# Set-up and engine balance of the masked-decay adjacency kernel: PSUM placement for the support rounds, evacuation of the transposed totals, middle-part split, and fused column count

A Trainium2 kernel in raw Bass, reviewed for correctness before it was run.

## The reference

~~~python
import numpy as np
import jax
import jax.numpy as jnp
def _softmax(x, axis=-1):
    return jax.nn.softmax(x, axis=axis)
def _gelu(x):
    return jax.nn.gelu(x, approximate=True)
def _silu(x):
    return jax.nn.silu(x)
def _sigmoid(x):
    return jax.nn.sigmoid(x)
def _layernorm(x, axis=-1, eps=1e-05):
    m = jnp.mean(x, axis=axis, keepdims=True)
    v = jnp.var(x, axis=axis, keepdims=True)
    return (x - m) / jnp.sqrt(v + eps)
def _scatter_add(tgt, idx, src, axis=0):
    return tgt.at[idx].add(src)
def _segment_sum(src, seg, n):
    return jax.ops.segment_sum(src, seg, n)
kernel_name = 'mk_adj_preln_d1_adj_r2_474416'
def setup_inputs(seed: int=0):
    np.random.seed(seed)
    _w = jnp.asarray
    def _rec_inputs():
        import jax
        import jax.numpy as jnp
        _gk = jax.random.key(seed)
        x = -9.806e-05 + 1 * jax.random.normal(jax.random.fold_in(_gk, 1), (4096, 64), jnp.float32)
        _a = jax.random.bernoulli(jax.random.fold_in(_gk, 2), 0.00390625, (4096, 4096))
        _af = _a.astype(jnp.float32)
        adj = _af
        return (x, adj)
    x, adj = _rec_inputs()
    def _L0_gnn_setup():
        import jax, jax.numpy as jnp
        import numpy as np
        N, D_IN, D_OUT = (4096, 64, 64)
        MAX_NEIGH = 100
        DECAY = 0.5
        key = jax.random.key(seed)
        k1, k2, k3, k4 = jax.random.split(key, 4)
        stdv = 1.0 / np.sqrt(D_OUT)
        inputs = {'input': jax.random.normal(k1, (N, D_IN), dtype=jnp.float32), 'adj': jax.random.randint(k2, (N, N), 0, 2).astype(jnp.float32), 'weight': jax.random.uniform(k3, (D_IN, D_OUT), minval=-stdv, maxval=stdv, dtype=jnp.float32), 'bias': jax.random.uniform(k4, (D_OUT,), minval=-stdv, maxval=stdv, dtype=jnp.float32)}
        return inputs
    _L0_gnn_all = _L0_gnn_setup()
    _L0_gnn_in = {k: v for k, v in _L0_gnn_all.items() if k in ('weight', 'bias')}
    del _L0_gnn_all
    return {'x': x, 'adj': adj, 'L0_gnn_weight': _L0_gnn_in['weight'], 'L0_gnn_bias': _L0_gnn_in['bias']}
def reference(x, adj, L0_gnn_weight, L0_gnn_bias):
    import jax
    import jax.numpy as jnp
    def _L0_gnn_ref(input, adj, weight, bias):
        import jax, jax.numpy as jnp
        import numpy as np
        N, D_IN, D_OUT = (4096, 64, 64)
        MAX_NEIGH = 100
        DECAY = 0.5
        support = input @ weight
        mask = (adj != 0).astype(support.dtype)
        rank = jnp.cumsum(mask, axis=1)
        deg = rank[:, -1:]
        k = jnp.minimum(deg, float(MAX_NEIGH))
        pos = rank - (deg - k)
        w = mask * jnp.where(pos > 0, DECAY ** (k - pos), 0.0)
        out = w @ support + bias
        return out
    h = jnp.maximum(_layernorm(x, axis=-1), 0.0)
    x = x + _L0_gnn_ref(h, adj, L0_gnn_weight, L0_gnn_bias)
    return x
_drawn_inputs = setup_inputs
def setup_inputs(seed=0):
    import zlib
    import numpy as np
    out = dict(_drawn_inputs(seed))
    spreads = {}
    factors = {}
    for name, (base, spread) in spreads.items():
        noise = np.random.default_rng([zlib.crc32(name.encode()), seed]).standard_normal(out[name].shape)
        drawn = base * np.exp(spread * noise) if base else spread * noise
        out[name] = jnp.asarray(drawn.astype(out[name].dtype))
    for name, factor in factors.items():
        out[name] = (out[name] * factor).astype(out[name].dtype)
    return out
~~~

## The kernel before

This version passed the check below.

~~~python
import concourse.bass as bass
from concourse import mybir
from contextlib import ExitStack
def gnn_decay_kernel(nc, x, adj, weight, bias, out):
    fp32 = mybir.dt.float32
    bf16 = mybir.dt.bfloat16
    i16 = mybir.dt.int16
    ALU = mybir.AluOpType
    ACT = mybir.ActivationFunctionType
    AX = mybir.AxisListType
    N, D = x.shape
    P = 128
    T = N // P
    NT = N // P
    GT = 4
    NG = NT // GT
    NC = GT
    LAG = T // 2
    AHEAD = 5
    TURN = 8
    MAX_NEIGH = 100
    STEP = 128.0
    OWN = 128 * STEP
    FUSED = 8
    SCALE = 2.0 ** (127 - MAX_NEIGH)
    EPS = 1e-5
    LEVELS = T.bit_length() - 1
    RND = 4
    RT = T // RND
    ROUNDS = range(RND - 1, -1, -1)
    adj_t = adj.rearrange("(n q) j -> n q j", q=P)
    out_p = out.rearrange("(m k q) d -> m q k d", q=P, k=2)
    ctx = ExitStack()
    with ctx:
        def sb(name, shape, dt):
            return ctx.enter_context(nc.sbuf_tensor(name, shape, dt))
        def pb(name, shape, dt):
            return ctx.enter_context(nc.psum_tensor(name, shape, dt))
        def sem(name):
            return ctx.enter_context(nc.semaphore(name))
        adj_f = sb("adj_f", [P, GT, N], fp32)
        masks = sb("masks", [P, 2, GT, N], bf16)
        part_sums = [sb(f"part_sums{l}", [P, 2 * P, T >> (l + 1)], bf16) for l in range(LEVELS - 1)]
        totals = sb("totals", [P, 2, GT, P], bf16)
        totals_t = sb("totals_t", [P, 2, GT, P], bf16)
        w_t = sb("w_t", [P, NC, 2, P], bf16)
        support = sb("support", [P, T, 3, D], bf16)
        x_rows = sb("x_rows", [P, NT, D], fp32)
        xb = x_rows
        bias_b = sb("bias_b", [P, D], fp32)
        sum_a = sb("sum_a", [P, 2, D], fp32)
        sum_b = sb("sum_b", [P, 2, D], fp32)
        x_cols = sb("x_cols", [P, T, D], fp32)
        cen = sb("cen", [P, T, D], fp32)
        h = x_cols
        h_t = sb("h_t", [P, T // 2, P], fp32)
        rest = sb("rest", [P, T, D], fp32)
        sq = rest
        row_sum = sb("row_sum", [P, T], fp32)
        mean = sb("mean", [P, T], fp32)
        sq_sum = sb("sq_sum", [P, T], fp32)
        var_eps = sb("var_eps", [P, T], fp32)
        std, rough, newton_a, newton_b = (sb(n, [P, T], fp32) for n in ("std", "rough", "newton_a", "newton_b"))
        rstd = sb("rstd", [P, T], fp32)
        w2 = sb("w2", [P, P], fp32)
        ident_f = sb("ident_f", [P, P], fp32)
        ident = sb("ident", [P, P], bf16)
        diag_past = sb("diag_past", [P, P], bf16)
        behind = sb("behind", [P, P], bf16)
        ones = sb("ones", [P, P], bf16)
        offset = sb("offset", [P, P], bf16)
        chain = [pb(f"chain{c}", [P, 512], fp32) for c in range(NC)]
        acc = pb("acc", [P, 2, 2, 512], fp32)
        x_loaded = sem("x_loaded")
        rows_loaded = sem("rows_loaded")
        weight_loaded = sem("weight_loaded")
        adj_loaded = [sem(f"adj_loaded{k}") for k in range(GT)]
        zeroed = sem("zeroed")
        w2_zeroed = sem("w2_zeroed")
        consts_ready = sem("consts_ready")
        ln_step = sem("ln_step")
        sum_ready = sem("sum_ready")
        mean_ready = sem("mean_ready")
        cen_ready = sem("cen_ready")
        sq_ready = sem("sq_ready")
        std_ready = sem("std_ready")
        h_ready = sem("h_ready")
        h_turned = sem("h_turned")
        h_t_ready = sem("h_t_ready")
        support_ps_ready = sem("support_ps_ready")
        high_ready = sem("high_ready")
        rest_ready = sem("rest_ready")
        low_ready = sem("low_ready")
        middle_ready = sem("middle_ready")
        mask_ready = sem("mask_ready")
        halved = sem("halved")
        fused = sem("fused")
        totals_ready = sem("totals_ready")
        totals_turned = sem("totals_turned")
        totals_t_ready = sem("totals_t_ready")
        chain_ready = [sem(f"chain_ready{c}") for c in range(NC)]
        w_ready = [sem(f"w_ready{c}") for c in range(NC)]
        pair_ready = sem("pair_ready")
        low_added = sem("low_added")
        middle_added = sem("middle_added")
        rows_done = sem("rows_done")
        stored = sem("stored")
        block = ctx.enter_context(nc.Block())
        @block.sync
        def _(sp):
            sp.dma_start(x_cols[:, :, :], x.rearrange("(p t) d -> p t d", t=T)).then_inc(x_loaded, 16)
            for k in range(GT):
                sp.dma_start(adj_f[:, k, :], adj_t[k]).then_inc(adj_loaded[k], 16)
            with sp.Fori(1, NG) as g:
                for k in range(GT):
                    sp.wait_ge(mask_ready, GT * g + (k + 1 - GT))
                    sp.dma_start(adj_f[:, k, :], adj_t[GT * g + k]).then_inc(adj_loaded[k], 16)
            with sp.Fori(0, 2 * NG) as q:
                sp.wait_ge(rows_done, q + 2)
                sp.dma_start(out_p[q], xb[:, bass.ds(2 * q, 2), :]).then_inc(stored, 16)
            sp.wait_ge(stored, 16 * 2 * NG)
        @block.gpsimd
        def _(pool):
            nc.gpsimd.memset(w2[:, :], 0.0).then_inc(w2_zeroed, 1)
            nc.gpsimd.memset(ident_f[:, :], 0.0).then_inc(zeroed, 1)
            nc.gpsimd.memset(ident[:, :], 0.0).then_inc(zeroed, 1)
            nc.gpsimd.memset(diag_past[:, :], 0.0).then_inc(zeroed, 1)
            nc.gpsimd.memset(behind[:, :], -STEP / OWN).then_inc(zeroed, 1)
            nc.gpsimd.memset(ones[:, :], 1.0).then_inc(consts_ready, 1)
            nc.gpsimd.memset(offset[:, :], -(OWN - MAX_NEIGH * STEP) / P).then_inc(consts_ready, 1)
            pool.wait_ge(zeroed, 4)
            for m, value in ((ident_f, 1.0), (ident, 1.0), (diag_past, -(OWN + STEP) / OWN)):
                nc.gpsimd.affine_select(out=m[:, :], in_=m[:, :], compare_op=ALU.not_equal, fill=value, base=0,
                                        pattern=[[-1, P]], channel_multiplier=1).then_inc(consts_ready, 1)
            nc.gpsimd.affine_select(out=behind[:, :], in_=behind[:, :], compare_op=ALU.is_gt, fill=0.0, base=0,
                                    pattern=[[-1, P]], channel_multiplier=1).then_inc(consts_ready, 1)
            pool.wait_ge(mean_ready, 1)
            nc.gpsimd.tensor_tensor(cen[:, :, :], x_cols[:, :, :], mean[:, :].unsqueeze(2).to_broadcast([P, T, D]),
                                    ALU.subtract).then_inc(cen_ready, 1)
            pool.wait_ge(ln_step, 7)
            pool.wait_ge(cen_ready, 1)
            for r in ROUNDS:
                ts = slice(r * RT, (r + 1) * RT)
                nc.gpsimd.tensor_tensor(h[:, ts, :], cen[:, ts, :],
                                        rstd[:, ts].unsqueeze(2).to_broadcast([P, RT, D]),
                                        ALU.mult).then_inc(h_ready, 1)
            for n, r in enumerate(ROUNDS):
                ts = slice(r * RT, (r + 1) * RT)
                pool.wait_ge(middle_ready, n + 1)
                nc.gpsimd.tensor_tensor(support[:, ts, 2, :], rest[:, ts, :], support[:, ts, 1, :],
                                        ALU.subtract).then_inc(low_ready, 1)
            pool.wait_ge(rows_loaded, 32)
            nc.gpsimd.tensor_tensor(xb[:, :, :], x_rows[:, :, :],
                                    bias_b[:, :].unsqueeze(1).to_broadcast([P, NT, D]),
                                    ALU.add).then_inc(rows_done, 1)
        @block.scalar
        def _(act):
            act.wait_ge(w2_zeroed, 1)
            act.dma_start(w2[0:D, 0:D], weight).then_inc(weight_loaded, 16)
            act.dma_start(w2[D:2 * D, D:2 * D], weight).then_inc(weight_loaded, 16)
            act.dma_start(bias_b[:, :], bias.rearrange("(a d) -> a d", a=1).to_broadcast([P, D]))\
               .then_inc(rows_loaded, 16)
            act.wait_ge(cen_ready, 1)
            nc.scalar.activation(sq[:, :, :], cen[:, :, :], ACT.Square).then_inc(sq_ready, 1)
            act.wait_ge(ln_step, 2)
            nc.scalar.activation(std[:, :], var_eps[:, :], ACT.Sqrt).then_inc(std_ready, 1)
            def turn_h(n):
                r = ROUNDS[n]
                act.wait_ge(h_turned, n + 1)
                nc.scalar.activation(h_t[:, 4 * r:4 * r + 4, :],
                                     acc[:, 1, n % 2, :].rearrange("p (a b) -> p a b", a=4),
                                     ACT.Relu).then_inc(h_t_ready, 1)
            def high_part(n):
                r = ROUNDS[n]
                act.wait_ge(support_ps_ready, n + 1)
                nc.scalar.activation(support[:, r * RT:(r + 1) * RT, 0, :],
                                     chain[2 + n % 2][:, :].rearrange("p (t d) -> p t d", d=D),
                                     ACT.Copy, scale=SCALE).then_inc(high_ready, 1)
            def middle_part(n):
                ts = slice(ROUNDS[n] * RT, (ROUNDS[n] + 1) * RT)
                act.wait_ge(rest_ready, n + 1)
                nc.scalar.activation(support[:, ts, 1, :], rest[:, ts, :], ACT.Copy).then_inc(middle_ready, 1)
            for n in range(RND + 2):
                if n < RND:
                    turn_h(n)
                if 1 <= n <= RND:
                    high_part(n - 1)
                if n >= 2:
                    middle_part(n - 2)
                if n == RND - 1:
                    act.dma_start(x_rows[:, :, :], x.rearrange("(n q) d -> q n d", q=P)).then_inc(rows_loaded, 16)
            def weigh(c, n, slot):
                act.wait_ge(chain_ready[c], n + 1)
                nc.scalar.activation(w_t[:, c, slot, :].bitcast(i16), chain[c][:, :P],
                                     ACT.Relu).then_inc(w_ready[c], 1)
            STEPS = NG * T
            START = LAG + TURN
            for n in range(START):
                for c in range(NC):
                    if n >= LAG * (c // 2):
                        weigh(c, n - LAG * (c // 2), n % 2)
            with act.Fori(0, (STEPS - START) // TURN) as u:
                for n in range(TURN):
                    for c in range(NC):
                        weigh(c, TURN * u + (START + n - LAG * (c // 2)), n % 2)
            for n in range(STEPS, STEPS + LAG):
                for c in (2, 3):
                    weigh(c, n - LAG, n % 2)
        @block.vector
        def _(dve):
            dve.wait_ge(x_loaded, 16)
            nc.vector.reduce_sum(row_sum[:, :], x_cols[:, :, :], AX.X).then_inc(sum_ready, 1)
            dve.wait_ge(sum_ready, 1)
            nc.vector.tensor_scalar(mean[:, :], row_sum[:, :], 1.0 / D, None, ALU.mult).then_inc(mean_ready, 1)
            def mask(v, i, h2):
                b, k, g = i // 2 % 2, i % 2 * 2 + h2, i // 2
                dve.wait_ge(adj_loaded[k], 32 * v + 16 * (g + 1))
                if g >= 2:
                    dve.wait_ge(chain_ready[k], 2 * T * v + T * (g - 1))
                nc.vector.tensor_scalar(masks[:, b, k, :], adj_f[:, k, :], 0.0, OWN,
                                        ALU.not_equal, ALU.mult).then_inc(mask_ready, 1)
            def tiles(i):
                b, p = i // 2 % 2, i % 2
                return masks[:, b, 2 * p:2 * p + 2, :].rearrange("q k (p t) -> q (k p) t", t=T)
            def halve(v, i, l):
                b, p = i // 2 % 2, i % 2
                half = T >> (l + 1)
                if l:
                    dve.wait_ge(halved, 4 * (LEVELS - 1) * v + ((LEVELS - 1) * i + l))
                    src = part_sums[l - 1]
                else:
                    dve.wait_ge(mask_ready, 8 * v + 2 * (i + 1))
                    src = tiles(i)
                if half > 1:
                    nc.vector.tensor_tensor(part_sums[l][:, :, :], src[:, :, 0:half], src[:, :, half:2 * half],
                                            ALU.add).then_inc(halved, 1)
                else:
                    nc.vector.tensor_tensor(totals[:, b, 2 * p:2 * p + 2, :].rearrange("q k p -> q (k p)"),
                                            src[:, :, 0], src[:, :, 1], ALU.add).then_inc(totals_ready, 1)
            def fuse(i):
                m = tiles(i)
                nc.vector.scalar_tensor_tensor(out=m[:, :, 0:FUSED], in0=m[:, :, 1:FUSED + 1],
                                               scalar=-(OWN + STEP) / OWN, in1=m[:, :, 0:FUSED], op0=ALU.mult,
                                               op1=ALU.add).then_inc(fused, 1)
            def turn_out(v, i):
                b, p = i // 2 % 2, i % 2
                dve.wait_ge(totals_turned, 4 * v + (i + 1))
                nc.vector.tensor_copy(totals_t[:, b, 2 * p:2 * p + 2, :],
                                      acc[:, b, p, 6 * D:6 * D + P].bitcast(bf16).rearrange("p (k i) -> p k i", k=2))\
                    .then_inc(totals_t_ready, 1)
            def combine(v, i, part):
                b, p = i // 2 % 2, i % 2
                ps = acc[:, b, p, 0:6 * D].rearrange("q (k s d) -> q k s d", k=2, s=3)
                rows = xb[:, bass.ds(8 * v + 2 * i, 2), :]
                if part == 0:
                    dve.wait_ge(pair_ready, 4 * v + (i + 1))
                    nc.vector.tensor_tensor(sum_a[:, :, :], ps[:, :, 2, :], rows, ALU.add).then_inc(low_added, 1)
                if part == 1:
                    dve.wait_ge(low_added, 4 * v + (i + 1))
                    nc.vector.tensor_tensor(sum_b[:, :, :], ps[:, :, 1, :], sum_a[:, :, :],
                                            ALU.add).then_inc(middle_added, 1)
                if part == 2:
                    dve.wait_ge(middle_added, 4 * v + (i + 1))
                    nc.vector.tensor_tensor(rows, ps[:, :, 0, :], sum_b[:, :, :], ALU.add).then_inc(rows_done, 1)
            def rest_part(n):
                ts = slice(ROUNDS[n] * RT, (ROUNDS[n] + 1) * RT)
                dve.wait_ge(high_ready, n + 1)
                nc.vector.scalar_tensor_tensor(
                    out=rest[:, ts, :], in0=chain[2 + n % 2][:, :].rearrange("p (t d) -> p t d", d=D), scalar=SCALE,
                    in1=support[:, ts, 0, :], op0=ALU.mult, op1=ALU.subtract).then_inc(rest_ready, 1)
            def rstd_rows():
                dve.wait_ge(sq_ready, 1)
                nc.vector.reduce_sum(sq_sum[:, :], sq[:, :, :], AX.X).then_inc(ln_step, 1)
                dve.wait_ge(ln_step, 1)
                nc.vector.tensor_scalar(var_eps[:, :], sq_sum[:, :], 1.0 / D, EPS, ALU.mult, ALU.add)\
                    .then_inc(ln_step, 1)
                dve.wait_ge(std_ready, 1)
                nc.vector.reciprocal(rough[:, :], std[:, :]).then_inc(ln_step, 1)
                dve.wait_ge(ln_step, 3)
                nc.vector.tensor_tensor(newton_a[:, :], rough[:, :], rough[:, :], ALU.mult).then_inc(ln_step, 1)
                dve.wait_ge(ln_step, 4)
                nc.vector.tensor_tensor(newton_b[:, :], newton_a[:, :], var_eps[:, :], ALU.mult).then_inc(ln_step, 1)
                dve.wait_ge(ln_step, 5)
                nc.vector.tensor_scalar(newton_a[:, :], newton_b[:, :], -0.5, 1.5, ALU.mult, ALU.add)\
                    .then_inc(ln_step, 1)
                dve.wait_ge(ln_step, 6)
                nc.vector.tensor_tensor(rstd[:, :], newton_a[:, :], rough[:, :], ALU.mult).then_inc(ln_step, 1)
            mask(0, 0, 0)
            rstd_rows()
            mask(0, 0, 1)
            for l in range(LEVELS):
                halve(0, 0, l)
            rest_part(0)
            rest_part(1)
            turn_out(0, 0)
            rest_part(2)
            rest_part(3)
            fuse(0)
            def pair(v, i):
                mask(v, i, 0)
                mask(v, i, 1)
                for l in range(LEVELS):
                    halve(v, i, l)
                    if i >= 4 and l == 1:
                        fuse(i)
                    if i >= 4 and 1 <= l <= 3:
                        combine(v, i - 4, l - 1)
                turn_out(v, i)
                if i < 4:
                    fuse(i)
            for i in (1, 2, 3):
                pair(0, i)
            dve.wait_ge(rows_done, 1)
            with dve.Fori(0, NG // 2 - 1) as v:
                for i in (4, 5, 6, 7):
                    pair(v, i)
            for i in range(4):
                for part in range(3):
                    combine(NG // 2 - 1, i, part)
        @block.tensor
        def _(pe):
            pe.wait_ge(consts_ready, 5)
            def turn_h(n):
                pe.wait_ge(h_ready, n + 1)
                if n >= 2:
                    pe.wait_ge(h_t_ready, n - 1)
                for q in range(4):
                    t = ROUNDS[n] * RT + 2 * q
                    last = nc.tensor.transpose(acc[:, 1, n % 2, q * P:(q + 1) * P],
                                               h[:, t:t + 2, :].rearrange("p t d -> p (t d)"), ident_f[:, :])
                last.then_inc(h_turned, 1)
            def make_support(n):
                pe.wait_ge(h_t_ready, n + 1)
                if n >= 2:
                    pe.wait_ge(rest_ready, n - 1)
                for q in range(4):
                    last = nc.tensor.matmul(chain[2 + n % 2][:, q * P:(q + 1) * P], h_t[:, 4 * ROUNDS[n] + q, :],
                                            w2[:, :], start=True, stop=True)
                last.then_inc(support_ps_ready, 1)
            pe.wait_ge(weight_loaded, 32)
            for n in range(RND + 1):
                if n < RND:
                    turn_h(n)
                if n:
                    make_support(n - 1)
            def turn_totals(u, j, p):
                q = 2 * j + p
                pe.wait_ge(totals_ready, 4 * u + (q + 1))
                if q >= 3:
                    pe.wait_ge(rows_done, 4 * u + (q - 2))
                for k in (2 * p, 2 * p + 1):
                    at = 6 * D + k % 2 * P // 2
                    last = nc.tensor.transpose(acc[:, j % 2, p, at:at + P // 2].bitcast(bf16), totals[:, j % 2, k, :],
                                               ident[:, :])
                last.then_inc(totals_turned, 1)
            def columns(b, c, s):
                return masks[:, b, c, :].rearrange("q (p t) -> q p t", t=T)[:, :, T - 1 - s]
            def count(u, j, c, s):
                b = j % 2
                if s == 0:
                    pe.wait_ge(totals_t_ready, 4 * u + (2 * j + c // 2 + 1))
                if not (isinstance(u, int) and u == 0 and j == 0 and s == 0):
                    pe.wait_ge(w_ready[c], 2 * T * u + (T * j + s))
                if s == T - FUSED:
                    pe.wait_ge(fused, 4 * u + (2 * j + c // 2 + 1))
                if s == 0:
                    nc.tensor.matmul(chain[c][:, :P], behind[:, :], totals_t[:, b, c, :],
                                     start=True, stop=False, skip_group_check=True)
                    nc.tensor.matmul(chain[c][:, :P], offset[:, :], ones[:, :],
                                     start=False, stop=False, skip_group_check=True)
                elif s < T - FUSED:
                    nc.tensor.matmul(chain[c][:, :P], columns(b, c, s - 1), diag_past[:, :],
                                     start=False, stop=False, skip_group_check=True)
                nc.tensor.matmul(chain[c][:, :P], columns(b, c, s), ident[:, :],
                                 start=False, stop=True, skip_group_check=True).then_inc(chain_ready[c], 1)
            def product(b, c, s):
                at = c % 2 * 3 * D
                mm = nc.tensor.matmul(acc[:, b, c // 2, at:at + 3 * D], w_t[:, c, s % 2, :],
                                      support[:, T - 1 - s, :, :].rearrange("p s d -> p (s d)"),
                                      start=(s == 0 and c % 2 == 0), stop=(s == T - 1), skip_group_check=True)
                if s == T - 1 and c % 2:
                    mm.then_inc(pair_ready, 1)
            def beat(u, j, c, s, first):
                count(u, j, c, s)
                if s:
                    if first and c < 2 and (s - 1) % RT == 0:
                        pe.wait_ge(low_ready, (s - 1) // RT + 1)
                    product(j % 2, c, s - 1)
                elif not first:
                    product(1 - j % 2, c, T - 1)
            def group(u, j, first, after):
                for s in range(T):
                    if s == LAG - AHEAD:
                        turn_totals(u, j, 1)
                    if s == T - AHEAD and after:
                        turn_totals(u, j + 1, 0)
                    if s == LAG and first:
                        pe.wait_ge(rest_ready, RND)
                    for c in (0, 1):
                        beat(u, j, c, s, first)
                    for c in (2, 3):
                        if s >= LAG:
                            beat(u, j, c, s - LAG, first)
                        elif not first:
                            beat(u, j - 1, c, s + T - LAG, False)
            turn_totals(0, 0, 0)
            group(0, 0, True, True)
            with pe.Fori(0, NG // 2 - 1) as u:
                for j in (1, 2):
                    group(u, j, False, True)
            group(0, NG - 1, False, False)
            for c in (0, 1):
                pe.wait_ge(w_ready[c], NG * T)
                product(1, c, T - 1)
            for s in range(T - LAG, T):
                for c in (2, 3):
                    beat(0, NG - 1, c, s, False)
            for c in (2, 3):
                pe.wait_ge(w_ready[c], NG * T)
                product(1, c, T - 1)
_INS = ["x", "adj", "L0_gnn_weight", "L0_gnn_bias"]
def kernel(**inputs):
    import numpy as np
    import concourse.bacc as bacc
    from concourse import mybir as mb
    from concourse.bass_utils import run_bass_kernel_spmd
    nc = bacc.Bacc("TRN2", target_bir_lowering=False, num_devices=1)
    arrays, args = {}, []
    for name in _INS:
        a = np.ascontiguousarray(inputs[name])
        arrays[f"in_{name}"] = a
        args.append(nc.dram_tensor(f"in_{name}", a.shape, mb.dt.from_np(a.dtype), kind="ExternalInput").ap())
    shape = inputs["x"].shape
    args.append(nc.dram_tensor("out_0", shape, mb.dt.float32, kind="ExternalOutput").ap())
    gnn_decay_kernel(nc, *args)
    r = run_bass_kernel_spmd(nc, [arrays], core_ids=[0])
    return r.results[0]["out_0"]
~~~

## The change

The change shortens the start-up and takes load off the Vector engine. Support rounds 2 and 3 get PSUM banks of their own in `acc[:, 1, ...]`, so the Tensor engine no longer waits for `rest_part` to free `chain[2]` and `chain[3]`. The copy of the transposed totals moves from Vector to Scalar, slotted into a new 16-step `phase` loop. The last two middle parts move from Scalar to GpSimd. Fewer mask columns are pre-combined (`FUSED = 6`), and the remaining columns use the `diag_past` matmul.

~~~diff
--- before.py
+++ after.py
@@ -20,9 +20,9 @@
     TURN = 8
     MAX_NEIGH = 100
     STEP = 128.0
     OWN = 128 * STEP
-    FUSED = 8
+    FUSED = 6
     SCALE = 2.0 ** (127 - MAX_NEIGH)
     EPS = 1e-5
     LEVELS = T.bit_length() - 1
     RND = 4
@@ -70,8 +70,10 @@
         ones = sb("ones", [P, P], bf16)
         offset = sb("offset", [P, P], bf16)
         chain = [pb(f"chain{c}", [P, 512], fp32) for c in range(NC)]
         acc = pb("acc", [P, 2, 2, 512], fp32)
+        def support_ps(n):
+            return (chain[2], chain[3], acc[:, 1, 0, :], acc[:, 1, 1, :])[n]
         x_loaded = sem("x_loaded")
         rows_loaded = sem("rows_loaded")
         weight_loaded = sem("weight_loaded")
         adj_loaded = [sem(f"adj_loaded{k}") for k in range(GT)]
@@ -145,9 +147,14 @@
                                         rstd[:, ts].unsqueeze(2).to_broadcast([P, RT, D]),
                                         ALU.mult).then_inc(h_ready, 1)
             for n, r in enumerate(ROUNDS):
                 ts = slice(r * RT, (r + 1) * RT)
-                pool.wait_ge(middle_ready, n + 1)
+                if n < 2:
+                    pool.wait_ge(middle_ready, n + 1)
+                else:
+                    pool.wait_ge(rest_ready, n + 1)
+                    nc.gpsimd.tensor_copy(support[:, ts, 1, :], rest[:, ts, :]).then_inc(middle_ready, 1)
+                    pool.wait_ge(middle_ready, n + 1)
                 nc.gpsimd.tensor_tensor(support[:, ts, 2, :], rest[:, ts, :], support[:, ts, 1, :],
                                         ALU.subtract).then_inc(low_ready, 1)
             pool.wait_ge(rows_loaded, 32)
             nc.gpsimd.tensor_tensor(xb[:, :, :], x_rows[:, :, :],
@@ -173,40 +180,51 @@
             def high_part(n):
                 r = ROUNDS[n]
                 act.wait_ge(support_ps_ready, n + 1)
                 nc.scalar.activation(support[:, r * RT:(r + 1) * RT, 0, :],
-                                     chain[2 + n % 2][:, :].rearrange("p (t d) -> p t d", d=D),
+                                     support_ps(n).rearrange("p (t d) -> p t d", d=D),
                                      ACT.Copy, scale=SCALE).then_inc(high_ready, 1)
             def middle_part(n):
                 ts = slice(ROUNDS[n] * RT, (ROUNDS[n] + 1) * RT)
                 act.wait_ge(rest_ready, n + 1)
                 nc.scalar.activation(support[:, ts, 1, :], rest[:, ts, :], ACT.Copy).then_inc(middle_ready, 1)
-            for n in range(RND + 2):
+            for n in range(RND + 1):
                 if n < RND:
                     turn_h(n)
-                if 1 <= n <= RND:
+                if n:
                     high_part(n - 1)
-                if n >= 2:
-                    middle_part(n - 2)
                 if n == RND - 1:
                     act.dma_start(x_rows[:, :, :], x.rearrange("(n q) d -> q n d", q=P)).then_inc(rows_loaded, 16)
+            def turn_out(v, i):
+                b, p = i // 2 % 2, i % 2
+                act.wait_ge(totals_turned, 4 * v + (i + 1))
+                nc.scalar.activation(totals_t[:, b, 2 * p:2 * p + 2, :],
+                                     acc[:, b, p, 6 * D:6 * D + P].bitcast(bf16).rearrange("p (k i) -> p k i", k=2),
+                                     ACT.Copy).then_inc(totals_t_ready, 1)
             def weigh(c, n, slot):
                 act.wait_ge(chain_ready[c], n + 1)
                 nc.scalar.activation(w_t[:, c, slot, :].bitcast(i16), chain[c][:, :P],
                                      ACT.Relu).then_inc(w_ready[c], 1)
-            STEPS = NG * T
-            START = LAG + TURN
-            for n in range(START):
-                for c in range(NC):
-                    if n >= LAG * (c // 2):
-                        weigh(c, n - LAG * (c // 2), n % 2)
-            with act.Fori(0, (STEPS - START) // TURN) as u:
-                for n in range(TURN):
+            def phase(v, i, first, last):
+                for n in range(LAG):
+                    if n == LAG - AHEAD + 1 and not isinstance(v, int) or (
+                            n == LAG - AHEAD + 1 and isinstance(v, int) and i + 1 < 2 * NG):
+                        turn_out(v, i + 1)
                     for c in range(NC):
-                        weigh(c, TURN * u + (START + n - LAG * (c // 2)), n % 2)
-            for n in range(STEPS, STEPS + LAG):
-                for c in (2, 3):
-                    weigh(c, n - LAG, n % 2)
+                        m = LAG * (i - c // 2) + n
+                        if not (first and c >= 2) and not (last and c < 2):
+                            weigh(c, 4 * LAG * v + m, m % 2)
+            turn_out(0, 0)
+            middle_part(0)
+            middle_part(1)
+            phase(0, 0, True, False)
+            for i in (1, 2, 3):
+                phase(0, i, False, False)
+            with act.Fori(0, NG // 2 - 2) as v:
+                for i in (4, 5, 6, 7):
+                    phase(v, i, False, False)
+            for i in range(2 * NG - 4, 2 * NG + 1):
+                phase(0, i, False, i == 2 * NG)
         @block.vector
         def _(dve):
             dve.wait_ge(x_loaded, 16)
             nc.vector.reduce_sum(row_sum[:, :], x_cols[:, :, :], AX.X).then_inc(sum_ready, 1)
@@ -241,14 +259,8 @@
                 m = tiles(i)
                 nc.vector.scalar_tensor_tensor(out=m[:, :, 0:FUSED], in0=m[:, :, 1:FUSED + 1],
                                                scalar=-(OWN + STEP) / OWN, in1=m[:, :, 0:FUSED], op0=ALU.mult,
                                                op1=ALU.add).then_inc(fused, 1)
-            def turn_out(v, i):
-                b, p = i // 2 % 2, i % 2
-                dve.wait_ge(totals_turned, 4 * v + (i + 1))
-                nc.vector.tensor_copy(totals_t[:, b, 2 * p:2 * p + 2, :],
-                                      acc[:, b, p, 6 * D:6 * D + P].bitcast(bf16).rearrange("p (k i) -> p k i", k=2))\
-                    .then_inc(totals_t_ready, 1)
             def combine(v, i, part):
                 b, p = i // 2 % 2, i % 2
                 ps = acc[:, b, p, 0:6 * D].rearrange("q (k s d) -> q k s d", k=2, s=3)
                 rows = xb[:, bass.ds(8 * v + 2 * i, 2), :]
@@ -265,9 +277,9 @@
             def rest_part(n):
                 ts = slice(ROUNDS[n] * RT, (ROUNDS[n] + 1) * RT)
                 dve.wait_ge(high_ready, n + 1)
                 nc.vector.scalar_tensor_tensor(
-                    out=rest[:, ts, :], in0=chain[2 + n % 2][:, :].rearrange("p (t d) -> p t d", d=D), scalar=SCALE,
+                    out=rest[:, ts, :], in0=support_ps(n).rearrange("p (t d) -> p t d", d=D), scalar=SCALE,
                     in1=support[:, ts, 0, :], op0=ALU.mult, op1=ALU.subtract).then_inc(rest_ready, 1)
             def rstd_rows():
                 dve.wait_ge(sq_ready, 1)
                 nc.vector.reduce_sum(sq_sum[:, :], sq[:, :, :], AX.X).then_inc(ln_step, 1)
@@ -291,12 +303,8 @@
             for l in range(LEVELS):
                 halve(0, 0, l)
             rest_part(0)
             rest_part(1)
-            turn_out(0, 0)
-            rest_part(2)
-            rest_part(3)
-            fuse(0)
             def pair(v, i):
                 mask(v, i, 0)
                 mask(v, i, 1)
                 for l in range(LEVELS):
@@ -304,13 +312,16 @@
                     if i >= 4 and l == 1:
                         fuse(i)
                     if i >= 4 and 1 <= l <= 3:
                         combine(v, i - 4, l - 1)
-                turn_out(v, i)
-                if i < 4:
-                    fuse(i)
-            for i in (1, 2, 3):
+            pair(0, 1)
+            rest_part(2)
+            rest_part(3)
+            fuse(0)
+            fuse(1)
+            for i in (2, 3):
                 pair(0, i)
+                fuse(i)
             dve.wait_ge(rows_done, 1)
             with dve.Fori(0, NG // 2 - 1) as v:
                 for i in (4, 5, 6, 7):
                     pair(v, i)
@@ -330,12 +341,10 @@
                                                h[:, t:t + 2, :].rearrange("p t d -> p (t d)"), ident_f[:, :])
                 last.then_inc(h_turned, 1)
             def make_support(n):
                 pe.wait_ge(h_t_ready, n + 1)
-                if n >= 2:
-                    pe.wait_ge(rest_ready, n - 1)
                 for q in range(4):
-                    last = nc.tensor.matmul(chain[2 + n % 2][:, q * P:(q + 1) * P], h_t[:, 4 * ROUNDS[n] + q, :],
+                    last = nc.tensor.matmul(support_ps(n)[:, q * P:(q + 1) * P], h_t[:, 4 * ROUNDS[n] + q, :],
                                             w2[:, :], start=True, stop=True)
                 last.then_inc(support_ps_ready, 1)
             pe.wait_ge(weight_loaded, 32)
             for n in range(RND + 1):
@@ -393,10 +402,8 @@
                     if s == LAG - AHEAD:
                         turn_totals(u, j, 1)
                     if s == T - AHEAD and after:
                         turn_totals(u, j + 1, 0)
-                    if s == LAG and first:
-                        pe.wait_ge(rest_ready, RND)
                     for c in (0, 1):
                         beat(u, j, c, s, first)
                     for c in (2, 3):
                         if s >= LAG:
~~~

## The check

The check is the build for the chip, then a run in the instruction-level simulator with its race detector on. The run must end, and the outputs must be finite and agree with the reference within bounds. The ways it can end:

A. it passes
B. a data race: two accesses to the same memory (SBUF, PSUM or DRAM) that nothing orders, a PSUM bank conflict among them
C. a semaphore race: a wait that different increments can meet, or an increment or clear that is not ordered with a wait and can change what the wait sees
D. deadlock or hang: instructions wait on each other for ever, whether the build finds the cycle, the simulator stops, or the run times out
E. NaN or inf turns up in an output or on the way
F. wrong values: finite, but they differ from the reference by more than the check allows
G. a read of memory that was never written or still holds another tile's data, or an access out of bounds
H. the build refuses the kernel: no space, an operand or instruction that the hardware rules do not allow, or a check of the builder such as low-precision accumulation
I. the chip stops the program with an error

## The review, before the run

**Support PSUM reuse (most risk).** `make_support(2)` and `(3)` now write the banks that hold `turn_h` output.
- `pe.wait_ge(h_t_ready, n + 1)` puts the write after Scalar has read the same bank.
- Scalar's `high_part` and Vector's `rest_part` on one bank are ordered by `high_ready`.
- The next writer of `acc[:, 1, 0]` is `turn_totals(0, 1, 0)` at s = 27. At s = 25 the Tensor engine passed `low_ready >= 4`. GpSimd raises that only after `rest_ready >= 4`, so both `rest_part` reads are done.

**Removed `pe.wait_ge(rest_ready, RND)`.** Chains 2 and 3 are first rewritten by `count` at s = 16, which waits for `totals_t_ready >= 2`. Scalar raises the 2 in `turn_out(0, 1)`, after `middle_part(1)` waited for `rest_ready >= 2`. Both chain reads are therefore ordered before the write.

**`turn_out` on Scalar.**
- The calls are pair 0, pairs 1–4 in phases 0–3, pairs 5–12 over two loop trips, then 13–15. That makes 16, matching 16 `totals_turned` increments.
- Bank `acc[b, p]` is free of Vector reads because `turn_totals` waits for `rows_done >= q - 2`, the combine of pair q-4.
- No product enters the bank before `count` at s = 0 has waited for `totals_t_ready`.
- The bf16 PSUM read is legal on ScalarE, and the copied totals are exact.

**Vector no longer waits for `totals_turned`.** Rewriting `totals` for pair i+4 now rests on the `chain_ready[k]` wait in `mask`. It requires all 32 counts of group g-2, and the transposes precede those counts on the Tensor engine. `totals_t` rewrites follow the later `totals_turned`, which lies behind the old reads.

**Weigh counts.** Phases 0–3, 4–11 (two trips of four) and 12–16 give indices 0–255 for chains 0 and 1 (phases 0–15) and for chains 2 and 3 (phases 1–16). The loop offset `4 * LAG * v` is 64, four phases. Slot `m % 2` matches `s % 2` because LAG is even.

**Deadlock.** The Tensor engine issues `turn_totals` for pair i+1 before step 11 of phase i. Scalar waits for it before weighing step 12, so the transpose never depends on that wait. Its totals need Vector's pair i+1, whose combine needs a pair finished at the start of phase i-1. At the start, `totals_ready >= 2` comes before `rest_part(2)`, and nothing in `rest_part(2)` or `(3)` needs a later Tensor step.

**`middle_ready`.** Scalar makes increments 1 and 2. GpSimd makes 3 and 4, after its own wait for 2. Each wait has one possible set of increments. The GpSimd copy is waited on before the subtraction reads it. `support` reaches the Tensor engine through `low_ready`, which follows high, rest and middle.

**FUSED = 6.** Fused writes cover columns t = 0–5. Counts with s < 26 read t >= 6, and s = 26 waits for `fused`. Early fuses run beside Tensor reads, as before, but the bytes are disjoint. The values 16384, -16512, -128 and 0 are exact in bf16. `fuse(0)` and `fuse(1)` follow their halving reads, and their order matches the wait numbers.

**PSUM bits.** `product` still starts a bank with `start=True` on the even chain only, so leftover support data is overwritten. The support matmuls write all 512 columns that are read.

**Space.** No tensors or semaphores are added.

**Least trust.** `support_ps(n).rearrange(...)` is called on a bare `chain` handle for n = 0 and 1, where the old code sliced with `[:, :]` first. For n = 2 and 3 it is an access pattern. If handles lacked `rearrange`, the build would stop; tensors are expected to offer it.

Chances: A 86%, B 4%, C 2%, D 2%, E 0.5%, F 1.5%, G 0.5%, H 3%, I 0.5%.

Forecast: A.

## The result

The version passed the check.

## Which parts matter

Each of these was run through the same check:

- the change without its part at lines 149 to 177 (from `pool.wait_ge(middle_ready, n + 1)`) of the kernel before: failed with a data race ("PsumBankConflict: PSUM bank conflict (core 0): Activation READ(chain2) and the earlier DVE READ(chain2) both use PSUM bank 2, partitions 0-31, and nothing orders them: the earlier instruction is DVE instruction #17 and engine Activation is only synchronized with DVE instructions through #10. Two engines may not access one 2048-byte PSUM bank within the same 32-partition quadrant at the same time, reads included and whether or not their bytes overlap (here partitions 0-127 on DVE and 0-127 on Activation): the bank is one single-ported RAM per partition an")
- the change without its part at lines 183 to 208 (from `for n in range(RND + 2):`) of the kernel before: failed with a data race ("RaceCondition: Single-core race (core 0) / WRITE(support) without proper synchronization with prior op WRITE(support) which is Activation instruction #17, but this WRITE is only synchronized with Activation instructions through #14. / Prior Instruction I-200 : ACT Activation wait:S[rest_ready]>=3 out=[dt.bfloat16@support_set+1600:[[6144, 128], [192, 8], [1, 64]]] in=[dt.float32@rest_set+512:[[2048, 128], [1, 512]], 0, 1, 0] func=ActivationFunctionType.Copy  update:S[middle_ready]++1")
- the change without its part at lines 245 to 269 (from `def turn_out(v, i):`) of the kernel before: failed with a data race ("PsumBankConflict: PSUM bank conflict (core 0): PE WRITE(chain2) and the earlier DVE READ(chain2) both use PSUM bank 2, partitions 0-31, and nothing orders them: the earlier instruction is DVE instruction #26 and engine PE is only synchronized with DVE instructions through #25. Two engines may not access one 2048-byte PSUM bank within the same 32-partition quadrant at the same time, reads included and whether or not their bytes overlap (here partitions 0-127 on DVE and 0-127 on PE): the bank is one single-ported RAM per partition and the hardware does not")

## Why

The pass and three runs with a part left out bear on the same area: who touches the support banks and the middle slice.

**Bank move of rounds 2 and 3.** Writer, Scalar reader and Vector reader must agree on `support_ps(n)`. The first left-out run restores `high_part` to `chain[2 + n % 2]`, and GpSimd's old loop with it, and fails with Scalar and Vector both reading `chain2`. Counting Vector code gives #1–2 for sum and mean, #3 a mask, #4–10 `rstd_rows`, #11 a mask, #12–16 five halvings. So #17 is `rest_part(0)`, and the Scalar read is `high_part(2)`. The old Tensor wait on `rest_ready` ordered these two, as did Scalar's own wait in `middle_part(0)`, which came before `high_part(2)`. The new code drops the first and moves the second after the last `high_part`, which holds only because the rounds no longer share a bank.

**Removed wait at `s == LAG`.** The third left-out run restores `rest_part` to the chain banks. Continuing the count, #17–18 are `rest_part(0)` and `(1)`, #19–25 are `pair(0, 1)`, and #26 is `rest_part(2)`. The tool says the Tensor engine is ordered with Vector only through #25. That is the last halving of pair 1, reached through `totals_ready` when the totals are transposed. In the passing version, #17 and #18 are the only Vector reads of chains 2 and 3 during set-up, and both lie before #25. Scalar's `high_part(0)` and `(1)` precede `turn_out(0, 1)`, whose `totals_t_ready` the first `count` on those chains awaits.

**Order of the two `acc` banks.** `turn_h(3)` has already written `acc[:, 1, 1]` when `make_support(2)` runs, and that call waits only for `h_t_ready` of 3. It is safe because round 2 goes to `acc[:, 1, 0]`, whose two `turn_h` results have been read. Swapping the last two entries of the tuple would let it overwrite round 3's turned rows before Scalar reads them (not run). The next writer of `acc[:, 1, 0]` is `turn_totals(0, 1, 0)`. It waits for `totals_ready` of 3, raised after `rest_part(2)` and `(3)` in Vector order.

**One writer for each middle slice.** The second left-out run keeps Scalar's old loop. The tool names the write waiting for `S[rest_ready]>=3`, which is `middle_part(2)`. By the code, the only other writer of that slice is GpSimd's new `tensor_copy`. The full change gives Scalar rounds 0 and 1, and GpSimd rounds 2 and 3. The second `pool.wait_ge(middle_ready, n + 1)` orders the copy before the subtraction. How the copy rounds matters little, because the low part is the remainder.

**Position of `turn_out` on Scalar.** It sits before `weigh` at `n = LAG - AHEAD + 1 = 12`. The Tensor engine transposes at step 11, after passing `count` at step 10, which needs `w_ready` of 10 in group 0. Placed at `n = 9`, Scalar would have raised only 9 and would wait for `totals_turned`. The Tensor engine would wait at step 10 for the tenth weigh, a deadlock (not run).

**Order once given by Vector's `turn_out`.** Vector no longer waits for `totals_turned` before rewriting `totals`. `mask` for pair i+4 waits for `chain_ready[k]` to cover the group two back, and those counts follow the transposes on the Tensor engine. Scalar's read of the shared bank is kept apart from Vector's earlier `combine` by `rows_done`, awaited in `turn_totals`, and from the later one by `totals_t_ready`, which `count` awaits before the products that lead to `pair_ready`.

**Counts.** The phases run 0–3, two trips of 4–7, then 12–16. They give 256 weighs per chain and, with `turn_out(0, 0)` before them, 16 `turn_out` calls.

**Not settled.** No run shown isolates `FUSED = 6`, the two dropped Tensor waits or the new Vector order. Two of the left-out runs would also have lacked increments (`middle_ready` of 3, any `totals_t_ready`), but the race report came first, so they show nothing about hangs. No timing is shown, so the gain in balance is open.

## On a chip

The simulator pass shows no speed, so whether the shorter start-up pays off is open; nothing shown measures it. On silicon the bank rule is real: the Trainium skill's page "PSUM — Partial Sum Buffer" says that two engines on one bank and quadrant at once, reads included, raise an error, and that colliding reads mostly return wrong data. The passing version therefore rests on its semaphores ordering these accesses on the chip as they do in the simulator.

## The review in hindsight

The forecast was right. The deciding step was following each removed wait to the order that replaces it. For `pe.wait_ge(rest_ready, RND)` it said "Both chain reads are therefore ordered before the write", through `totals_t_ready` and `middle_part(1)`. The third left-out run agrees: the Tensor engine is ordered with Vector through #25, which covers `rest_part(0)` and `(1)`, and stops just before `rest_part(2)`. That message points to a second route, through `totals_ready`, which the review named only under deadlock and did not need here.

It also caught the quieter loss, that Vector no longer waits for `totals_turned`, and found the `chain_ready` wait in `mask` that stands in for it.

Its least trust went to `rearrange` on a bare `chain` handle, a builder question the pass closed. Its "most risk" went to the support PSUM reuse, and the left-out runs bear that out: the delicate place was the agreement of writer and both readers on `support_ps(n)`, and the single writer of each middle slice. The review covered the banks, but did not say that the edits in `high_part`, `rest_part` and `make_support` must move together.

## What to carry to other kernels

When a wait is deleted because a buffer moved, list every engine that reads or writes the old and the new place, and check that all were moved. Two of the left-out runs here failed because one reader kept the old bank. Count instructions to see how far the remaining semaphores order each engine: in the third left-out run the unordered read, #26, came just one Vector instruction after the last ordered one, #25, while in the passing version the last Vector read of those chains is #18. When work moves between engines, make sure the old engine stops doing it, and remember that two reads of one PSUM bank within the same 32-partition quadrant by different engines also need an order.
